# A change to a kernel

A Trainium2 kernel in raw Bass. Each change is traced through the code before it is run; then its result is given, and at the end why.

## The inputs

The reference program's inputs, by name, type and shape:

~~~text
L0_attn_hidden_states: float32 [2, 512, 256]
L0_attn_Wq: float32 [256, 256]
L0_attn_Wk: float32 [256, 256]
L0_attn_Wv: float32 [256, 256]
L0_attn_Wo: float32 [256, 256]
L0_attn_o_norm_w: float32 [16]
L0_ffn_gate_w: float32 [256, 8]
L0_ffn_w_gate: float32 [8, 256, 176]
L0_ffn_w_up: float32 [8, 256, 176]
L0_ffn_w_down: float32 [8, 176, 256]
L0_ffn_sw_gate: float32 [256, 352]
L0_ffn_sw_up: float32 [256, 352]
L0_ffn_sw_down: float32 [352, 256]
L1_attn_Wl: float32 [256, 320]
L1_attn_bl: float32 [320]
L1_attn_Wr: float32 [256, 320]
L1_attn_br: float32 [320]
L1_attn_conv_w: float32 [4, 1, 320]
L1_attn_conv_b: float32 [320]
L1_attn_Wa: float32 [320, 320]
L1_attn_ba: float32 [320]
L1_attn_Wi: float32 [320, 320]
L1_attn_bi: float32 [320]
L1_attn_lam: float32 [320]
L1_attn_Wo: float32 [320, 256]
L1_attn_bo: float32 [256]
L1_ffn_select_weight: float32 [8, 256, 8]
L1_ffn_select_mean_diff: float32 [8, 256]
L1_ffn_imp_center: float32 [8]
L1_ffn_imp_slope: float32 [8]
L1_ffn_lora_update: float32 [8, 256, 8]
L1_ffn_lora_degen: float32 [8, 256, 8]
L1_ffn_bias_w: float32 [8, 256]
L1_ffn_debias_w: float32 [8, 256]
~~~

## The kernel

This version passes the check below. Parts that the changes do not touch are left out, as marked.

~~~python
from contextlib import ExitStack
import numpy as np
import concourse.bass as bass
from concourse import mybir
ALU = mybir.AluOpType
ACT = mybir.ActivationFunctionType
AX = mybir.AxisListType
F32 = mybir.dt.float32
F32R = mybir.dt.float32r
BF16 = mybir.dt.bfloat16
P = 128
B, S, D = 2, 512, 256
T = B * S // P
TB = S // P
KD = D // P
LN_EPS = 1e-5
NEG = -1e30
H, DH, BLK, TOPK = 16, 16, 32, 4
NBLK = S // BLK
GATE_ROW = NBLK + TOPK
HG = 4
# ... lines 22 to 26 left out
CH = ECH + SCH
EROW = E + 8 - EK
HALVES = 2
STEPS = HALVES * CH
# ... lines 31 to 35 left out
SLOTS = 4
HID = 320
HT = -(-HID // P)
# ... lines 39 to 43 left out
def unit_loads(g):
    heads = list(range(HG * g, HG * g + HG))
    loads = [(0, heads), (1, heads[:2]), (1, heads[2:])]
# ... lines 47 to 59 stand in the diff
def spread(ap, axis, n):
    v = ap.unsqueeze(axis)
    shape = list(v.shape)
    shape[axis] = n
    return v.broadcast_to(shape)
# ... lines 65 to 67 left out
    def sb(self, name, shape, dt=F32):
        return self.ctx.enter_context(self.nc.sbuf_tensor(name, shape, dt))
# ... lines 70 to 75 left out
    def link(ins):
        done[0] += 1
        ins.then_inc(sem, 1)
        eng.wait_ge(sem, done[0])
# ... lines 80 to 84 left out
def layer0(nc, a, x1, cst):
    ctx = ExitStack()
    with ctx:
        m = Mem(nc, ctx)
        ident, ident_b = cst["ident"], cst["ident_b"]
        tri = m.sb("tri", [P, 2, P], BF16)
# ... lines 91 to 97 stand in the diff
        biasT = m.sb("biasT", [P, 2, 512], BF16)
        QS = m.sb("QS", [P, H, T * P], BF16)
        KS = m.sb("KS", [P, H, T * P], BF16)
        V = m.sb("V", [P, T, H, 32])
        mx = m.sb("mx", [P, T, H])
        mr = m.sb("mr", [P, 2, TB, H])
        ms = m.sb("ms", [P, T, 3, H], BF16)
# ... lines 105 to 108 left out
        cs = m.sb("cs", [P, T, 64], BF16)
        combT = m.sb("combT", [64, T * P], BF16)
# ... lines 111 to 113 left out
        gates = m.sb("gates", [P, TB - 1, H, GATE_ROW])
        top = m.sb("top", [P, H, 8])
# ... lines 116 to 131 stand in the diff
        sin = early.sb("sin", [P, TB, DH])
        gate_add = early.sb("gate_add", [P, TB, NBLK])
        future = early.sb("future", [P, NBLK])
        headmask = early.sb("headmask", [P, 8, NBLK])
        st = early.sb("st", [P, T, 6])
        mv = early.sb("mv", [P, T, 2])
        ve = early.sb("ve", [P, T])
        rstd = early.sb("rstd", [P, T])
# ... lines 140 to 153 stand in the diff
        msT = m.sb("msT", [48, 2, 512], BF16)
        wo = PT[:, 0, :].rearrange("p (k n) -> p k n", n=D)
        wo_h = m.sb("wo_h", [P, KD, D], F32R)
        wo_l = m.sb("wo_l", [P, KD, D], F32R)
        bank = [m.ps(f"bank{i}") for i in range(8)]
        bank_b = [bank[i][:, :].bitcast(BF16) for i in range(8)]
# ... lines 160 to 163 left out
        sem_wp, sem_wo, sem_const, x_again = (m.sem(n) for n in ("wp_in", "wo_in", "const_in", "x_again"))
# ... lines 165 to 167 left out
        xT_ready, xh_ready, xl_ready = m.sem("xT_ready"), m.sem("xh_ready"), m.sem("xl_ready")
        wph_ready, wpl_ready, woh_ready, wol_ready = (m.sem(n) for n in ("wph", "wpl", "woh", "wol"))
        qk_ready, vg_ready, qk_read, vg_read = (m.sem(n) for n in ("qk_ready", "vg_ready", "qk_read", "vg_read"))
        rope_ready = m.sem("rope_ready")
        qkT_ready, X_ready, H_ready, R1_ready, M_ready, L_ready = (
            m.sem(n) for n in ("qkT_ready", "X_ready", "H_ready", "R1_ready", "M_ready", "L_ready"))
        parts_out = [m.sem(f"parts_out{i}") for i in range(2)]
# ... lines 175 to 177 left out
        kmb_ready, gate_ready, gate_read, bias_ready = (
            m.sem(n) for n in ("kmb_ready", "gate_ready", "gate_read", "bias_ready"))
        biasT_ready, biasT_read, bias_out = m.sem("biasT_ready"), m.sem("biasT_read"), m.sem("bias_out")
        e_in, e_out, comb_ready, combT_ready, combT_read = (
            m.sem(n) for n in ("e_in", "e_out", "comb_ready", "combT_ready", "combT_read"))
        w_in = [m.sem("w_in0"), m.sem("w_in1")]
        wh_ready, wl_ready = m.sem("wh_ready"), m.sem("wl_ready")
        G_ready, U_ready, th_ready, G_read, g_ready, gh_ready, gl_ready, down_done = (
            m.sem(n) for n in ("G_ready", "U_ready", "th_ready", "G_read", "g_ready", "gh_ready", "gl_ready",
# ... lines 187 to 205 left out
        def _(sp):
# ... lines 207 to 209 left out
            sp.dma_start(cst["ident"][:, :], a["c_ident"]).then_inc(cst["ident_in"], 16)
            sp.dma_start(wp[:, :, :], a["w_proj"].rearrange("(k p) n -> p k n", p=P)).then_inc(sem_wp, 16)
            for dst, src in ((cos[:, :, :], a["c_cos"]), (sin[:, :, :], a["c_sin"]),
# ... lines 213 to 215 left out
                             (onorm[:, :], a["L0_attn_o_norm_w"].unsqueeze(0).broadcast_to([P, DH]))):
                sp.dma_start(dst, src).then_inc(sem_const, 16)
            sp.dma_start(KS[R_BIAS:R_ALL, :, :], spread(a["c_kconst"], 1, H)).then_inc(kconst_ready, 16)
            def load_chunk(s):
                c = s % CH
                if s >= 2:
                    sp.wait_ge(wh_ready, s - 1)
                    sp.wait_ge(wl_ready, s - 1)
                sp.dma_start(wr[:, s % 2, :, :], a["w_chunks"][c]).then_inc(w_in[s % 2], 16)
            def stack_bias(b):
                sp.wait_ge(biasT_read, 2 * (b + 1))
                sp.dma_start(bias_dram[b].rearrange("(f p) t -> p f t", p=P),
                             biasT[:, :, :]).then_inc(bias_out, 16)
# ... lines 229 to 237 stand in the diff
                    sp.wait_ge(H_ready, n + 1)
                    sp.wait_ge(M_ready, n + 1)
                    sp.wait_ge(L_ready, n + 1)
                    sp.dma_start(parts_dram[b, which, :, half * P:(half + 1) * P, :].rearrange("l p t -> p l t"),
                                 parts[:, n % 2, :, :]).then_inc(parts_out[n % 2], 16)
                    if half == 0:
                        continue
                    sp.wait_ge(parts_out[0], 16 * (n // 2 + 1))
                    sp.wait_ge(parts_out[1], 16 * (n // 2 + 1))
                    dst, done = ((QS, q_stacked), (KS, k_stacked))[which]
                    for r, pair in enumerate(STACK):
# ... lines 249 to 267 stand in the diff
                        sp.dma_start(QS[R_MAX:R_ALL, :, b * S:(b + 1) * S],
                                     max_dram[b].rearrange("(l h) t -> l h t", l=3)).then_inc(q_stacked[b], 16)
        @block.gpsimd
        def _(pool):
# ... lines 272 to 277 left out
            pool.memset(cs[:, :, :], 0.0).then_inc(init_done, 1)
# ... lines 279 to 284 left out
            pool.tensor_tensor(wp_l[:, :, :], wp[:, :, :], wp_h[:, :, :].bitcast(F32), ALU.subtract).then_inc(wpl_ready, 1)
            def split_chunk(s):
                pool.wait_ge(wh_ready, s + 1)
                if s >= 3:
                    pool.wait_ge(down_done, s - 2)
                pool.tensor_tensor(wl[:, s % 3, :, :], wr[:, s % 2, :, :], wh[:, s % 3, :, :].bitcast(F32),
                                   ALU.subtract).then_inc(wl_ready, 1)
            def inverse_roots(w):
# ... lines 293 to 332 stand in the diff
            act.wait_ge(sem_wp, 16)
            act.copy(wp_h[:, :, :], wp[:, :, :]).then_inc(wph_ready, 1)
            for n in range(2 * B):
                b, c = n // 2, n % 2
                act.wait_ge(xT_ready, n + 1)
                act.copy(xh[:, c, b * S:(b + 1) * S], bank[n][:, :]).then_inc(xh_ready, 1)
            def values(t):
                act.wait_ge(vg_ready, t + 1)
                act.wait_ge(init_done, 1)
# ... lines 342 to 386 stand in the diff
                if v == 0:
                    act.wait_ge(wol_ready, 1)
                for k in (2 * v, 2 * v + 1):
                    u = k // HG
                    n = S - (u % TB) * P
                    act.wait_ge(B_ready, k + 1)
                    if k >= 8:
                        act.wait_ge(PV_done, u - 1)
                    act.activation(PT[:, k % 8, 0:n], bank[k % 2][:, 0:n], ACT.Exp,
                                   scale=float(DH) ** -0.5).then_inc(P_ready, 1)
            for s in range(STEPS):
                act.wait_ge(G_ready, s + 1)
# ... lines 399 to 404 stand in the diff
                slot(s * SLOTS + 1)
                act.wait_ge(g_ready, s + 1)
                if s >= 2:
                    act.wait_ge(down_done, s - 1)
# ... lines 409 to 426 stand in the diff
        @block.vector
        def _(dve):
            link = chain(dve, dve_step)
            for b in range(B):
# ... lines 431 to 438 left out
                dve.tensor_scalar(ve[:, tb], mv[:, tb, 1], LN_EPS, None, ALU.add).then_inc(var_ready, 1)
            for b in range(B):
                dve.wait_ge(rstd_ready, b + 1)
                for t in range(b * TB, (b + 1) * TB):
                    dve.tensor_scalar(xn[:, t, :], x[:, t, :], mv[:, t, 0:1], rstd[:, t:t + 1],
                                      ALU.subtract, ALU.mult).then_inc(xn_ready, 1)
            for n in range(2 * B):
                b, c = n // 2, n % 2
                dve.wait_ge(xh_ready, n + 1)
                dve.tensor_tensor(xl[:, c, b * S:(b + 1) * S], bank[n][:, :],
                                  xh[:, c, b * S:(b + 1) * S].bitcast(F32), ALU.subtract).then_inc(xl_ready, 1)
            dve.wait_ge(sem_const, 16 * 9)
# ... lines 451 to 486 stand in the diff
                    dve.wait_ge(init_done, 1)
                    if b:
# ... lines 489 to 495 stand in the diff
                if i == 0:
                    dve.tensor_copy(bias[:, t, :, :], spread(future[:, :], 1, H)).then_inc(bias_ready, 1)
                    return
                dve.wait_ge(gate_read, b * (TB - 1) + i)
                dve.wait_ge(bias_ready, t)
                for h in range(H):
                    ins = dve.max(top[:, h, :], gates[:, i - 1, h, :])
                link(ins)
                for h in range(H):
                    ins = dve.match_replace(picked[:, h, :], top[:, h, :], gates[:, i - 1, h, :], SENT)
                link(ins)
                dve.tensor_scalar(bias[:, t, :, :], picked[:, :, 0:NBLK], SENT_TEST, NEG, ALU.is_lt,
                                  ALU.mult).then_inc(bias_ready, 1)
            def router_in():
                dve.wait_ge(vg_read, T)
                link(dve.tensor_reduce(rm[:, 0, :], lg[:, :, :], AX.X, ALU.max))
                dve.tensor_tensor(rt[:, 0, :, :], lg[:, :, :], spread(rm[:, 0, :], 2, E), ALU.subtract).then_inc(e_in, 1)
            def router_out():
# ... lines 514 to 529 left out
                dve.tensor_tensor(cs[:, :, 2 * E:3 * E], rt[:, 3, :, :], cs[:, :, E:2 * E],
                                  ALU.subtract).then_inc(comb_ready, 1)
            def head_maxima(k):
# ... lines 533 to 536 left out
                dve.tensor_reduce(mx[:, b * TB + i, heads[0]:heads[-1] + 1],
                                  bank[k % 2][:, 0:len(heads) * n].rearrange("p (h n) -> p h n", n=n),
                                  AX.X, ALU.max).then_inc(A_read, 1)
            def maxima_parts(b):
# ... lines 541 to 546 left out
                dve.tensor_tensor(ms[:, tb, 2, :], mr[:, 1, :, :], ms[:, tb, 1, :],
                                  ALU.subtract).then_inc(max_ready, 1)
            def out_rows(w):
# ... lines 550 to 552 left out
                dve.tensor_copy(oT[:, :], bank[2][:, :]).then_inc(oT_ready, 1)
# ... lines 554 to 562 left out
            def rms_sums(w):
# ... lines 564 to 573 left out
                dve.tensor_scalar(small[:, 1, :, :], small[:, 0, :, :], 1.0 / DH, None, ALU.mult).then_inc(rms_in, 1)
            def rms_scale(w):
                tb, hs = heads_of(w)
                dve.wait_ge(rms_out, w + 1)
                link(dve.tensor_tensor(sq, ob[:, tb, hs, 0:DH], spread(small[:, 2, :, :], 3, DH), ALU.mult))
                dve.tensor_tensor(xn[:, tb, hs.start * DH:hs.stop * DH].rearrange("p t (h d) -> p t h d", d=DH), sq,
# ... lines 580 to 587 stand in the diff
                        maxima_parts(b)
                if out_unit(q, 0) is not None:
                    out_rows(out_unit(q, 0))
                if out_unit(q, 1) is not None:
                    out_tokens(out_unit(q, 1))
                if out_unit(q, 3) is not None:
                    rms_sums(out_unit(q, 3))
                if out_unit(q, 5) is not None:
                    rms_scale(out_unit(q, 5))
# ... lines 597 to 601 left out
            def silu_y(n):
                dve.wait_ge(yth_ready, n + 1)
# ... lines 604 to 622 stand in the diff
                if s >= 1:
                    dve.wait_ge(g_ready, s)
                dve.scalar_tensor_tensor(out=s2[:, :], in0=th[:, :], scalar=1.0, in1=bank[3][:, :],
                                         op0=ALU.add, op1=ALU.mult).then_inc(G_read, 1)
                slot(s * SLOTS)
                dve.wait_ge(U_ready, s + 1)
# ... lines 629 to 632 left out
                if c < ECH:
                    link(dve.scalar_tensor_tensor(out=uv[:, :], in0=s2[:, :], scalar=0.5, in1=bank[4][:, :],
                                                  op0=ALU.mult, op1=ALU.mult))
                    dve.tensor_tensor(gb[:, :], uv[:, :], bank[5][:, :], ALU.mult).then_inc(g_ready, 1)
                else:
                    dve.scalar_tensor_tensor(out=gb[:, :], in0=s2[:, :], scalar=0.5, in1=bank[4][:, :],
# ... lines 639 to 651 stand in the diff
                dve.wait_ge(onh_ready, n + 1)
                part = (slice(None), n % 2, slice((n // 2) * S, (n // 2 + 1) * S))
                dve.tensor_tensor(xl[part], bank[n][:, :], xh[part].bitcast(F32), ALU.subtract).then_inc(onl_ready, 1)
            silu_y(1)
            for t in range(T):
# ... lines 657 to 662 left out
                dve.tensor_tensor(x1[:, t, :], xr[:, t, :], y[:, t, :], ALU.add).then_inc(x1_ready, 1)
        @block.tensor
        def _(pe):
# ... lines 666 to 674 left out
            def project(t):
                pe.wait_ge(xl_ready, 2 * (t // TB + 1))
                if t >= 2:
                    pe.wait_ge(qk_read, t - 1)
                    pe.wait_ge(vg_read, t - 1)
                for c in range(KD):
                    ins = split_matmul(pe, bank[4 + t % 2][:, :], xh[:, c, tokens(t)], xl[:, c, tokens(t)],
                                       wp_h[:, c, 0:512], wp_l[:, c, 0:512], c == 0, c == KD - 1)
                ins.then_inc(qk_ready, 1)
                for c in range(KD):
# ... lines 685 to 737 stand in the diff
                    pe.wait_ge(q_stacked[b], 16 * (len(STACK) + 1))
                    pe.wait_ge(k_stacked[b], 16 * len(STACK))
# ... lines 740 to 746 stand in the diff
                    pe.matmul(out, QS[0:R_MAX, h, b * S + i * P:b * S + (i + 1) * P],
                              KS[0:R_MAX, h, b * S:b * S + n], start=True, stop=False)
                    ins = pe.matmul(out[:, n - P:n], ident_b[:, :], tri[:, 0, :], start=False, stop=True)
                ins.then_inc(A_ready, 1)
            def scores_by_key(k):
                b, g, j = unit_of(k // HG)
# ... lines 753 to 761 left out
                pe.matmul(out[:, 0:n], KS[0:R_ALL, h, b * S + j * P:b * S + (j + 1) * P],
                          QS[0:R_ALL, h, b * S + j * P:(b + 1) * S], start=True, stop=False)
# ... lines 764 to 770 stand in the diff
                ins.then_inc(maxT_ready, 1)
            def values_sum(u):
                b, g, j = unit_of(u)
                q = u // TB
                pe.wait_ge(P_ready, HG * (u + 1))
# ... lines 776 to 779 left out
                for c in range(HG):
                    k = HG * u + c
                    ins = pe.matmul(bank[2][32 * c:32 * (c + 1), j * P:S], V[:, b * TB + j, HG * g + c, :],
                                    PT[:, k % 8, 0:S - j * P], start=(j == 0), stop=(j == TB - 1))
# ... lines 784 to 790 stand in the diff
            def gate_product(s):
# ... lines 792 to 800 left out
            def up_product(s):
# ... lines 802 to 804 left out
                if s >= 1:
                    pe.wait_ge(g_ready, s)
# ... lines 807 to 809 left out
                if c < ECH:
                    if out_unit(s * SLOTS - 1, 1) is not None:
                        pe.wait_ge(ob_ready, out_unit(s * SLOTS - 1, 1) + 1)
                    ins = pe.matmul(bank[5][:, :], ksel[:, c, :], combT[:, part], start=True, stop=True)
                ins.then_inc(U_ready, 1)
            def down(s, k):
# ... lines 816 to 822 left out
                                       wh[:, w, 2, :], wl[:, w, 2, :], c == 0 and o == 0, c == CH - 1, skip=True)
# ... lines 824 to 831 stand in the diff
                        transpose_maxima(b)
                v = q - B_SLOT
                if 0 <= v < B_SLOTS:
                    for k in (2 * v, 2 * v + 1):
                        scores_by_key(k)
                if v > 0 and v * 2 % HG == 0 and v <= B_SLOTS:
                    values_sum(v * 2 // HG - 1)
                if out_unit(q, 1) is not None:
                    transpose_out(out_unit(q, 1))
# ... lines 841 to 846 stand in the diff
                    down(s - 1, 0)
                slot(s * SLOTS + 2)
# ... lines 849 to 858 stand in the diff
                for i in range(TB):
                    ins = pe.transpose(bank[n][:, i * P:(i + 1) * P], xn[:, b * TB + i, c * P:(c + 1) * P], ident[:, :])
# ... lines 861 to 871 left out
def layer1(nc, a, x1, out, cst):
    ctx = ExitStack()
    with ctx:
        m = Mem(nc, ctx)
        ident = cst["ident"]
# ... lines 877 to 896 left out
        xn = m.sb("xn1", [P, T, D])
# ... lines 898 to 915 left out
        w_o = acts[:, 2, 0:HT * D].rearrange("p (k n) -> p k n", n=D)
# ... lines 917 to 928 left out
        bank = [m.ps(f"lbank{i}") for i in range(8)]
# ... lines 930 to 935 left out
        var_ready, rstd_ready, xn_ready, nsq_ready = (sem(n) for n in ("var", "rstd", "xn", "nsq"))
        xT_ready, xh_ready, xl_ready = sem("xT"), sem("xh"), sem("xl")
# ... lines 938 to 943 left out
        L_ready, left_ready, prod_ready, ph_ready, pl_ready, O_ready = (
# ... lines 945 to 956 left out
        def _(sp):
            def load(dst, src, s):
                sp.dma_start(dst, src).then_inc(w_in[s], 16)
# ... lines 960 to 973 left out
            for t in range(T):
                sp.wait_ge(out_ready, t + 1)
                sp.dma_start(dst[:, t, :], o1[t // TB][:, t % TB, :]).then_inc(stored, 16)
            sp.wait_ge(stored, 16 * T)
        @block.gpsimd
        def _(pool):
# ... lines 980 to 986 left out
            for k, (lo, raw, hi) in enumerate(((w_lr_l, w_lr, w_lr_h), (w_ai_l, w_ai, w_ai_h), (w_o_l, w_o, w_o_h))):
                pool.wait_ge(wh_ready, k + 1)
                pool.tensor_tensor(lo[:, :, :], raw, hi[:, :, :].bitcast(F32), ALU.subtract).then_inc(wl_ready, 1)
            def rests_of_u(b):
                for p in range(HT):
                    n = b * HT + p
                    pool.wait_ge(uh_ready, n + 1)
                    pool.tensor_tensor(ul[:, b, p, :], u[:, b, p, :], uh[:, b, p, :].bitcast(F32),
                                       ALU.subtract).then_inc(ul_ready, 1)
            def rests_of_products(b):
                for p in range(HT):
# ... lines 998 to 1000 left out
                    pool.tensor_tensor(pl[:, p, :], drv[:, p, :], ph[:, p, :].bitcast(F32),
                                       ALU.subtract).then_inc(pl_ready, 1)
# ... lines 1003 to 1010 left out
        def _(act):
# ... lines 1012 to 1023 left out
            def convolution_in(b):
                for p in range(HT):
# ... lines 1026 to 1029 left out
                    act.activation(rin[:, n % 2, TAPS - 1:], bank[4 + p][:, :], ACT.Identity,
                                   bias=vec[:, 1, p:p + 1]).then_inc(rin_ready, 1)
                    act.wait_ge(rin_ready, n + 1)
                    act.activation(cv[:, n % 2, :], rin[:, n % 2, 0:S], ACT.Identity, scale=vec[:, 6, p:p + 1],
                                   bias=vec[:, 2, p:p + 1]).then_inc(tap_ready, 1)
# ... lines 1035 to 1038 left out
            def left_gelu(b):
                for p in range(HT):
                    act.wait_ge(L_ready, b * HT + p + 1)
                    act.activation(left[:, b, p, :], bank[p][:, :], ACT.Gelu_apprx_tanh,
                                   bias=vec[:, 0, p:p + 1]).then_inc(left_ready, 1)
            def decays(b):
# ... lines 1045 to 1048 left out
                for p in range(HT):
                    n = b * HT + p
                    act.wait_ge(A_ready, n + 1)
                    act.activation(ta[:, p, :], bank[p][:, :], ACT.Tanh, scale=0.5,
                                   bias=vec2[:, 4, p:p + 1]).then_inc(ta_ready, 1)
                    act.wait_ge(ta_ready, n + 1)
                    act.activation(sqd[:, p, :], ta[:, p, :], ACT.Exp, scale=vec2[:, 7, p:p + 1],
                                   bias=vec2[:, 7, p:p + 1]).then_inc(sqd_ready, 1)
                    act.activation(dec[:, p, :], ta[:, p, :], ACT.Exp, scale=vec2[:, 6, p:p + 1],
                                   bias=vec2[:, 6, p:p + 1]).then_inc(dec_ready, 1)
# ... lines 1059 to 1061 left out
                for p in range(HT):
                    act.wait_ge(I_ready, b * HT + p + 1)
                    act.activation(ti[:, p, :], bank[3 + p][:, :], ACT.Tanh, scale=0.5,
                                   bias=vec2[:, 5, p:p + 1]).then_inc(ti_ready, 1)
# ... lines 1066 to 1413 left out
def program(nc, a, out):
    with ExitStack() as ctx:
        m = Mem(nc, ctx)
        x1 = m.sb("x1", [P, T, D])
        cst = {"ident": m.sb("ident", [P, P]), "ident_b": m.sb("ident_b", [P, P], BF16),
               "ident_in": m.sem("ident_in")}
# ... lines 1420 to 1439 left out
~~~

## The check

Each version is built for the chip and then run in the instruction-level simulator with its race detector on. The run must end, and the outputs must be finite and agree with the reference within bounds. A version can fail by a data race, a semaphore race, a deadlock, NaN or inf, wrong values, a read of memory that it has not written, or a refusal by the build. The simulator fills memory that was never written with NaN and refuses most reads of bytes that still belong to an earlier tile. The race detector takes semaphore waits and drains, with what follows from them, as order. Queue order serves between TensorE's matmuls and transposes, except in the row-tile case below; on another engine it does not order a compute instruction's write after an earlier compute instruction's read, whatever the distance. It also counts as data races, when nothing orders them, two engines on one PSUM bank and 32-partition quadrant, reads included; two matmuls from different row tiles of one tiling mode into one bank and quadrant; and two Pool instructions in which different Q7 cores both read or both write the same 16 partitions, the cores being counted from each operand's start partition. A wait on an engine's compute instruction covers its earlier compute instructions. Most reads of SBUF or PSUM bytes last written under another tensor's name are refused, padding included.

## Change 1, to the kernel above

~~~diff
--- before.py
+++ after.py
@@ -47,13 +47,19 @@
     loads += [(i, [h]) for i in (2, 3) for h in heads]
     return loads
 LOADS = len(unit_loads(0))
+PREP_SLOT = [0, 5]
+GATE_SLOT = [4, 9]
+SELECT_SLOTS = [[4, 5, 6], [14, 18, 22]]
+BIAS_SLOT = [7, 24]
+A_SLOT = 12
 A_SLOTS = B * NG * LOADS // 2
-B_SLOT = A_SLOTS + 2
+MAX_SLOTS = [A_SLOT + A_SLOTS // B, A_SLOT + A_SLOTS]
+B_SLOT = A_SLOT + A_SLOTS + 2
 B_SLOTS = B * NG * TB * HG // 2
+UNIT_SLOTS = TB * HG // 2
+SLOT_END = B_SLOT + B_SLOTS + 2
+WO_STEP = 6
 YTH_STEP = (B_SLOT + B_SLOTS // 2) // SLOTS + 2
-UNIT_SLOTS = TB * HG // 2
-MAX_SLOTS = [A_SLOTS // B, A_SLOTS]
-BIAS_STEP = TB - 1
 def out_unit(q, lag):
     v = q - B_SLOT - UNIT_SLOTS - lag
     return v // UNIT_SLOTS if v >= 0 and v % UNIT_SLOTS == 0 and v // UNIT_SLOTS < B * NG else None
@@ -91,7 +97,7 @@
         ksel = m.sb("ksel", [64, ECH, P], BF16)
         onorm = m.sb("onorm", [P, DH])
         mhalf = m.sb("mhalf", [P, P])
-        xn = x1
+        x = xn = x1
         xh = m.sb("xh", [P, KD, T * P], F32R)
         xl = m.sb("xl", [P, KD, T * P], F32R)
         bias = m.sb("bias", [P, T, H, NBLK], BF16)
@@ -116,16 +122,16 @@
         picked = m.sb("picked", [P, H, GATE_ROW])
         early_ctx = ExitStack()
         early = Mem(nc, early_ctx)
-        x = early.sb("x", [P, T, D])
-        wp = early.sb("wp", [P, KD, 776])
         wp_h = early.sb("wp_h", [P, KD, 776], F32R)
         wp_l = early.sb("wp_l", [P, KD, 776], F32R)
-        rot_a = early.sb("rot_a", [P, 512])
-        rot_b = early.sb("rot_b", [P, 512])
-        qkr = early.sb("qkr", [P, TB, 512])
+        rot_b = early.sb("rot_b", [P, 2, 512])
+        rot_a = early.sb("rot_a", [P, 2, 512])
+        wp = early.sb("wp", [P, KD, 776])
+        qkr = early.sb("qkr", [P, T, 512])
         X = early.sb("X", [P, 4, 512])
-        R1 = wp[:, :, 0:512]
-        parts = early.sb("parts", [P, 2, 3, 512], BF16)
+        R1 = rot_a
+        parts = (wp[:, :, :].rearrange("p k n -> p (k n)")[:, 0:1536].bitcast(BF16)
+                 .rearrange("p (i l t) -> p i l t", i=2, l=3))
         km = early.sb("km", [P, 4, NBLK])
         kmb = early.sb("kmb", [P, 4, 8, NBLK])
         cos = early.sb("cos", [P, TB, DH])
@@ -140,14 +146,14 @@
         rpick = early.sb("rpick", [P, T, EROW])
         rtop = early.sb("rtop", [P, T, 8])
         early_ctx.close()
-        PT = m.sb("PT", [P, 8, 512])
-        oT = m.sb("oT", [P, 512])
         th = m.sb("th", [P, 512])
         s2 = m.sb("s2", [P, 512])
         uv = m.sb("uv", [P, 512])
         gb = m.sb("gb", [P, 512])
         gh = m.sb("gh", [P, 2, 512], F32R)
         gl = m.sb("gl", [P, 2, 512], F32R)
+        PT = m.sb("PT", [P, 8, 512])
+        oT = m.sb("oT", [P, 512])
         y = m.sb("y", [P, T, D])
         ob = m.sb("ob", [P, T, H, DH + 1])
         small = m.sb("small", [P, 3, TB, HG])
@@ -229,9 +235,7 @@
                 sp.wait_ge(bias_out, 16 * (b + 1))
                 sp.dma_start(QS[R_BIAS:R_MAX, :, b * S:(b + 1) * S],
                              bias_dram[b].rearrange("(h n) t -> n h t", n=NBLK)).then_inc(q_stacked[b], 16)
-            load_chunk(0)
-            load_chunk(1)
-            for b in range(B):
+            def stack_parts(b):
                 for k in range(4):
                     n = 4 * b + k
                     which, half = k // 2, k % 2
@@ -249,19 +253,23 @@
                         sp.dma_start(dst[r * DH:(r + 1) * DH, :, b * S:(b + 1) * S],
                                      parts_dram[b, which, pair[which]].rearrange("(h d) t -> d h t", d=DH)
                                      ).then_inc(done[b], 16)
-                if b == 0:
+            for s in range(STEPS):
+                load_chunk(s)
+                if s == 2:
+                    stack_parts(0)
+                if s == 3:
                     stack_bias(0)
-            sp.wait_ge(combT_read, 1)
-            sp.dma_start(wo[:, :, :], a["w_o"].rearrange("(k p) n -> p k n", p=P)).then_inc(sem_wo, 16)
-            for s in range(2, STEPS):
-                load_chunk(s)
-                if s == BIAS_STEP + 3:
+                    stack_parts(1)
+                if s == 4:
+                    sp.wait_ge(U_ready, 1)
+                    sp.dma_start(wo[:, :, :], a["w_o"].rearrange("(k p) n -> p k n", p=P)).then_inc(sem_wo, 16)
+                if s == BIAS_SLOT[1] // SLOTS + 3:
                     stack_bias(1)
-                if s == (B_SLOT + B_SLOTS // 2) // SLOTS + 5:
+                if s == (B_SLOT + B_SLOTS // 2) // SLOTS + 4:
                     sp.wait_ge(PV_done, NG * TB)
                     sp.dma_start(xr, a["x"].rearrange("(t p) d -> p t d", p=P)).then_inc(x_again, 16)
                 for b in range(B):
-                    if s == MAX_SLOTS[b] // SLOTS + 4:
+                    if s == MAX_SLOTS[b] // SLOTS + 3:
                         sp.wait_ge(maxT_read, b + 1)
                         sp.dma_start(max_dram[b], msT[:, b, :]).then_inc(max_out, 16)
                         sp.wait_ge(max_out, 16 * (b + 1))
@@ -293,40 +301,41 @@
                 pool.wait_ge(rms_in, w + 1)
                 pool.tensor_tensor(small[:, 2, :, :], small[:, 1, :, :],
                                    mhalf[:, 0:TB * HG].rearrange("p (i h) -> p i h", h=HG), ALU.pow).then_inc(rms_out, 1)
-            def third_parts(b):
-                for k in range(4):
-                    n = 4 * b + k
-                    pool.wait_ge(M_ready, n + 1)
-                    pool.wait_ge(R1_ready, n + 1)
-                    if n >= 2:
-                        pool.wait_ge(parts_out[n % 2], 16 * (n // 2))
-                    pool.tensor_tensor(parts[:, n % 2, 2, :], R1[:, n % 2, :], parts[:, n % 2, 1, :],
-                                       ALU.subtract).then_inc(L_ready, 1)
+            def slot(q):
+                for b in range(B):
+                    if PREP_SLOT[b] <= q < PREP_SLOT[b] + 4:
+                        n = 4 * b + q - PREP_SLOT[b]
+                        pool.wait_ge(M_ready, n + 1)
+                        pool.wait_ge(R1_ready, n + 1)
+                        if n >= 2:
+                            pool.wait_ge(parts_out[n % 2], 16 * (n // 2))
+                        pool.tensor_tensor(parts[:, n % 2, 2, :], R1[:, n % 2, :], parts[:, n % 2, 1, :],
+                                           ALU.subtract).then_inc(L_ready, 1)
+                if out_unit(q, 4) is not None:
+                    inverse_roots(out_unit(q, 4))
+            split_chunk(0)
             for t in range(T):
                 pool.wait_ge(qk_read, t + 1)
-                if t >= TB:
-                    pool.wait_ge(qkT_ready, 4)
-                pool.tensor_tensor(qkr[:, t % TB, :], rot_a[:, :], rot_b[:, :],
+                pool.tensor_tensor(qkr[:, t, :], rot_a[:, t % 2, :], rot_b[:, t % 2, :],
                                    ALU.add).then_inc(rope_ready, 1)
-                if t == TB - 1:
-                    third_parts(0)
-            third_parts(1)
-            split_chunk(0)
             for s in range(STEPS):
                 if s + 1 < STEPS:
                     split_chunk(s + 1)
+                slot(s * SLOTS)
+                slot(s * SLOTS + 1)
                 pool.wait_ge(gh_ready, s + 1)
                 if s >= 2:
                     pool.wait_ge(down_done, s - 1)
                 pool.tensor_tensor(gl[:, s % 2, :], gb[:, :], gh[:, s % 2, :].bitcast(F32),
                                    ALU.subtract).then_inc(gl_ready, 1)
-                if s == 1:
+                if s == WO_STEP:
                     pool.wait_ge(woh_ready, 1)
                     pool.tensor_tensor(wo_l[:, :, :], wo[:, :, :], wo_h[:, :, :].bitcast(F32),
                                        ALU.subtract).then_inc(wol_ready, 1)
-                for q in range(s * SLOTS, (s + 1) * SLOTS):
-                    if out_unit(q, 4) is not None:
-                        inverse_roots(out_unit(q, 4))
+                slot(s * SLOTS + 2)
+                slot(s * SLOTS + 3)
+            for q in range(STEPS * SLOTS, SLOT_END):
+                slot(q)
             inverse_roots(B * NG - 1)
         @block.scalar
         def _(act):
@@ -342,45 +351,45 @@
                 vg = bank[6 + t % 2]
                 act.copy(V[:, t, :, 0:DH], vg[:, 0:D].rearrange("p (h d) -> p h d", d=DH))
                 act.copy(lg[:, t, :], vg[:, D:D + E]).then_inc(vg_read, 1)
-            def first_parts(b):
-                for k in range(4):
-                    n = 4 * b + k
-                    act.wait_ge(X_ready, n + 1)
-                    if n >= 2:
-                        act.wait_ge(parts_out[n % 2], 16 * (n // 2))
-                    act.copy(parts[:, n % 2, 0, :], X[:, n % 4, :]).then_inc(H_ready, 1)
-                    act.wait_ge(R1_ready, n + 1)
-                    act.copy(parts[:, n % 2, 1, :], R1[:, n % 2, :]).then_inc(M_ready, 1)
             def split_chunk(s):
                 act.wait_ge(w_in[s % 2], 16 * (s // 2 + 1))
                 if s >= 3:
                     act.wait_ge(down_done, s - 2)
                 act.copy(wh[:, s % 3, :, :], wr[:, s % 2, :, :]).then_inc(wh_ready, 1)
             def bias_rows(b):
-                for f in range(2):
-                    act.wait_ge(biasT_ready, 4 if b else f + 1)
-                    src = bank_b[2][:, f * 512:(f + 1) * 512] if b else bank_b[6 + f][:, 0:512]
-                    if b:
-                        act.wait_ge(bias_out, 16)
-                    act.copy(biasT[:, f, :], src).then_inc(biasT_read, 1)
-            for t in range(TB):
+                act.wait_ge(biasT_ready, b + 1)
+                if b:
+                    act.wait_ge(bias_out, 16)
+                act.copy(biasT[:, :, :].rearrange("p f t -> p (f t)"), bank_b[2][:, :]).then_inc(biasT_read, 1)
+            split_chunk(0)
+            for t in range(T):
                 values(t)
-            first_parts(0)
-            for t in range(TB, T):
-                values(t)
-            bias_rows(0)
             act.wait_ge(e_in, 1)
             act.activation(rt[:, 1, :, :], rt[:, 0, :, :], ACT.Exp).then_inc(e_out, 1)
-            first_parts(1)
-            split_chunk(0)
-            act.wait_ge(combT_ready, 1)
-            act.copy(combT[:, :], bank_b[6][0:64, :]).then_inc(combT_read, 1)
             def half_silu(n):
                 act.wait_ge(PV_done, NG * TB)
                 act.wait_ge(y_read, 2 * (n + 1))
                 act.activation(yth[:, n * TB:(n + 1) * TB, :], y[:, n * TB:(n + 1) * TB, :], ACT.Tanh,
                                scale=0.5).then_inc(yth_ready, 1)
             def slot(q):
+                for b in range(B):
+                    if PREP_SLOT[b] <= q < PREP_SLOT[b] + 4:
+                        k = q - PREP_SLOT[b]
+                        n = 4 * b + k
+                        act.wait_ge(qkT_ready, n + 1)
+                        if b:
+                            act.wait_ge(gate_ready, 1)
+                            act.wait_ge(kmb_ready, 2)
+                            act.wait_ge(R1_ready, 4)
+                        act.copy(X[:, k, :], bank[n % 2][:, :]).then_inc(X_ready, 1)
+                        if n >= 2:
+                            act.wait_ge(parts_out[n % 2], 16 * (n // 2))
+                        act.wait_ge(X_ready, n + 1)
+                        act.copy(parts[:, n % 2, 0, :], X[:, k, :]).then_inc(H_ready, 1)
+                        act.wait_ge(R1_ready, n + 1)
+                        act.copy(parts[:, n % 2, 1, :], R1[:, n % 2, :]).then_inc(M_ready, 1)
+                    if q == BIAS_SLOT[b]:
+                        bias_rows(b)
                 v = q - B_SLOT
                 if not 0 <= v < B_SLOTS:
                     return
@@ -399,6 +408,9 @@
                 if s >= 1:
                     act.wait_ge(G_read, s)
                 act.activation(th[:, :], bank[3][:, :], ACT.Tanh, scale=0.5).then_inc(th_ready, 1)
+                if s == 0:
+                    act.wait_ge(combT_ready, 1)
+                    act.copy(combT[:, :], bank_b[6][0:64, :]).then_inc(combT_read, 1)
                 slot(s * SLOTS)
                 if s + 1 < STEPS:
                     split_chunk(s + 1)
@@ -409,18 +421,19 @@
                 act.copy(gh[:, s % 2, :], gb[:, :]).then_inc(gh_ready, 1)
                 slot(s * SLOTS + 2)
                 slot(s * SLOTS + 3)
-                if s == 1:
+                if s == WO_STEP:
                     act.wait_ge(sem_wo, 16)
                     act.copy(wo_h[:, :, :], wo[:, :, :]).then_inc(woh_ready, 1)
-                if s == BIAS_STEP:
-                    bias_rows(1)
                 for b in range(B):
                     if s == (MAX_SLOTS[b] + 1) // SLOTS:
                         act.wait_ge(maxT_ready, b + 1)
                         act.copy(msT[:, b, :], bank_b[2][0:48, 0:512]).then_inc(maxT_read, 1)
                 if s == YTH_STEP:
                     half_silu(0)
-            half_silu(1)
+            for q in range(STEPS * SLOTS, SLOT_END):
+                slot(q)
+                if q == STEPS * SLOTS + 1:
+                    half_silu(1)
             for n in range(2 * B):
                 act.wait_ge(onT_ready, n + 1)
                 act.copy(xh[:, n % 2, (n // 2) * S:(n // 2 + 1) * S], bank[n][:, :]).then_inc(onh_ready, 1)
@@ -451,36 +464,33 @@
             def rotate(t):
                 i = t % TB
                 dve.wait_ge(qk_ready, t + 1)
-                if t:
-                    dve.wait_ge(rope_ready, t)
+                if t >= 2:
+                    dve.wait_ge(rope_ready, t - 1)
                 qk = bank[4 + t % 2][:, :].rearrange("p (h s e) -> p h s e", s=2, e=DH // 2)
-                rb = rot_b[:, :].rearrange("p (h s e) -> p h s e", s=2, e=DH // 2)
-                dve.tensor_tensor(rot_a[:, :].rearrange("p (h d) -> p h d", d=DH),
+                rb = rot_b[:, t % 2, :].rearrange("p (h s e) -> p h s e", s=2, e=DH // 2)
+                dve.tensor_tensor(rot_a[:, t % 2, :].rearrange("p (h d) -> p h d", d=DH),
                                   bank[4 + t % 2][:, :].rearrange("p (h d) -> p h d", d=DH),
                                   spread(cos[:, i, :], 1, 2 * H), ALU.mult)
                 dve.tensor_tensor(rb[:, :, 0, :], qk[:, :, 1, :], spread(sin[:, i, 0:DH // 2], 1, 2 * H), ALU.mult)
                 dve.tensor_tensor(rb[:, :, 1, :], qk[:, :, 0, :], spread(sin[:, i, DH // 2:DH], 1, 2 * H),
                                   ALU.mult).then_inc(qk_read, 1)
-            def key_means_and_rests(b):
-                for k in range(4):
-                    n = 4 * b + k
-                    dve.wait_ge(qkT_ready, n + 1)
-                    if n >= 4:
-                        dve.wait_ge(gate_ready, 1)
-                        dve.wait_ge(H_ready, n - 3)
-                    dve.tensor_copy(X[:, k, :], bank[k][:, :]).then_inc(X_ready, 1)
-                    dve.wait_ge(H_ready, n + 1)
-                    if n >= 2:
-                        dve.wait_ge(L_ready, n - 1)
-                    dve.tensor_tensor(R1[:, n % 2, :], X[:, k, :], parts[:, n % 2, 0, :],
-                                      ALU.subtract).then_inc(R1_ready, 1)
-                    if k >= 2:
-                        w = 2 * b + k - 2
-                        link(dve.tensor_reduce(km[:, w, :], X[:, k, :].rearrange("p (n e) -> p n e", e=BLK),
-                                               AX.X, ALU.add))
-                        dve.scalar_tensor_tensor(out=kmb[:, w, :, :], in0=spread(km[:, w, :], 1, 8),
-                                                 scalar=1.0 / BLK, in1=headmask[:, :, :], op0=ALU.mult,
-                                                 op1=ALU.mult).then_inc(kmb_ready, 1)
+            def key_means_and_rest(b, k):
+                n = 4 * b + k
+                dve.wait_ge(X_ready, n + 1)
+                dve.wait_ge(H_ready, n + 1)
+                if n >= 2:
+                    dve.wait_ge(L_ready, n - 1)
+                else:
+                    dve.wait_ge(rope_ready, T)
+                dve.tensor_tensor(R1[:, n % 2, :], X[:, k, :], parts[:, n % 2, 0, :],
+                                  ALU.subtract).then_inc(R1_ready, 1)
+                if k >= 2:
+                    w = 2 * b + k - 2
+                    link(dve.tensor_reduce(km[:, w, :], X[:, k, :].rearrange("p (n e) -> p n e", e=BLK),
+                                           AX.X, ALU.add))
+                    dve.scalar_tensor_tensor(out=kmb[:, w, :, :], in0=spread(km[:, w, :], 1, 8),
+                                             scalar=1.0 / BLK, in1=headmask[:, :, :], op0=ALU.mult,
+                                             op1=ALU.mult).then_inc(kmb_ready, 1)
             def gates_in(b):
                 for i in range(1, TB):
                     dve.wait_ge(gate_ready, b + 1)
@@ -489,7 +499,7 @@
                         dve.wait_ge(bias_ready, TB)
                     o = (i - 1) % 2 * H * NBLK
                     dve.tensor_tensor(gates[:, i - 1, :, 0:NBLK],
-                                      bank[4 + (i - 1) // 2][:, o:o + H * NBLK].rearrange("p (h n) -> p h n", n=NBLK),
+                                      bank[(i - 1) // 2][:, o:o + H * NBLK].rearrange("p (h n) -> p h n", n=NBLK),
                                       spread(gate_add[:, i, :], 1, H), ALU.add).then_inc(gate_read, 1)
             def select(t):
                 b, i = t // TB, t % TB
@@ -580,8 +590,18 @@
                                   onorm[:, :].unsqueeze(1).unsqueeze(1).broadcast_to([P, TB, HG, DH]),
                                   ALU.mult).then_inc(on_ready, 1)
             def slot(q):
-                if q < A_SLOTS:
-                    for k in (2 * q, 2 * q + 1):
+                for b in range(B):
+                    if PREP_SLOT[b] <= q < PREP_SLOT[b] + 4:
+                        key_means_and_rest(b, q - PREP_SLOT[b])
+                    if q == GATE_SLOT[b]:
+                        gates_in(b)
+                    for i in range(1, TB):
+                        if q == SELECT_SLOTS[b][i - 1]:
+                            if i == 1:
+                                select(b * TB)
+                            select(b * TB + i)
+                if A_SLOT <= q < A_SLOT + A_SLOTS:
+                    for k in (2 * (q - A_SLOT), 2 * (q - A_SLOT) + 1):
                         head_maxima(k)
                 for b in range(B):
                     if q + 1 == MAX_SLOTS[b]:
@@ -604,19 +624,10 @@
                 half = y[:, n * TB:(n + 1) * TB, :]
                 link(dve.scalar_tensor_tensor(out=half, in0=yth[:, n * TB:(n + 1) * TB, :], scalar=1.0, in1=half,
                                               op0=ALU.add, op1=ALU.mult))
-            for t in range(TB):
-                rotate(t)
-            key_means_and_rests(0)
-            for t in range(TB, T):
+            for t in range(T):
                 rotate(t)
             router_in()
-            gates_in(0)
-            for t in range(TB):
-                select(t)
-            key_means_and_rests(1)
             router_out()
-            gates_in(1)
-            select(TB)
             for s in range(STEPS):
                 c = s % CH
                 dve.wait_ge(th_ready, s + 1)
@@ -639,13 +650,13 @@
                                              op0=ALU.mult, op1=ALU.mult).then_inc(g_ready, 1)
                 for q in range(s * SLOTS + 1, (s + 1) * SLOTS):
                     slot(q)
-                if s < TB - 1:
-                    select(TB + 1 + s)
                 if s == CH:
                     take_y(0)
                 if s == YTH_STEP + 1:
                     silu_y(0)
             take_y(1)
+            for q in range(STEPS * SLOTS, SLOT_END):
+                slot(q)
             rms_sums(B * NG - 1)
             rms_scale(B * NG - 1)
             for n in range(2 * B):
@@ -685,53 +696,48 @@
                     ins = split_matmul(pe, bank[6 + t % 2][:, 0:264], xh[:, c, tokens(t)], xl[:, c, tokens(t)],
                                        wp_h[:, c, 512:776], wp_l[:, c, 512:776], c == 0, c == KD - 1)
                 ins.then_inc(vg_ready, 1)
-            def transpose_qk(b):
-                pe.wait_ge(rope_ready, (b + 1) * TB)
-                pe.wait_ge(xl_ready, 2 * B)
-                for k in range(4):
-                    if b:
-                        pe.wait_ge(X_ready, k + 1)
-                    for i in range(TB):
-                        ins = pe.transpose(bank[k][:, i * P:(i + 1) * P], qkr[:, i, k * P:(k + 1) * P], ident[:, :])
-                    ins.then_inc(qkT_ready, 1)
+            def transpose_qk(b, k):
+                n = 4 * b + k
+                if k == 0:
+                    pe.wait_ge(rope_ready, (b + 1) * TB)
+                if b and k < 2:
+                    pe.wait_ge(gate_read, TB - 1)
+                if n >= 2:
+                    pe.wait_ge(X_ready, n - 1)
+                for i in range(TB):
+                    ins = pe.transpose(bank[n % 2][:, i * P:(i + 1) * P], qkr[:, b * TB + i, k * P:(k + 1) * P],
+                                       ident[:, :])
+                ins.then_inc(qkT_ready, 1)
             def block_gates(b):
                 pe.wait_ge(kmb_ready, 2 * (b + 1))
-                pe.wait_ge(qk_read, T)
-                if b:
-                    pe.wait_ge(gate_read, TB - 1)
+                pe.wait_ge(X_ready, 4 * (b + 1))
                 for i in range(1, TB):
                     for f in range(2):
                         o = (i - 1) % 2 * H * NBLK + f * P
-                        ins = pe.matmul(bank[4 + (i - 1) // 2][:, o:o + P], X[:, f, i * P:(i + 1) * P],
+                        ins = pe.matmul(bank[(i - 1) // 2][:, o:o + P], X[:, f, i * P:(i + 1) * P],
                                         kmb[:, 2 * b + f, :, :], start=True, stop=True)
                 ins.then_inc(gate_ready, 1)
             def transpose_bias(b):
                 pe.wait_ge(bias_ready, (b + 1) * TB)
+                if b:
+                    pe.wait_ge(biasT_read, 1)
+                for f in range(2):
+                    for i in range(TB):
+                        ins = pe.transpose(bank_b[2][:, f * 512 + i * P:f * 512 + (i + 1) * P],
+                                           bias[:, b * TB + i, f * 8:(f + 1) * 8, :], ident_b[:, :])
+                ins.then_inc(biasT_ready, 1)
+            def transpose_comb():
                 pe.wait_ge(sem_const, 16 * 9)
-                pe.wait_ge(vg_read, T)
-                for f in range(2):
-                    out = bank_b[2][:, f * 512:(f + 1) * 512] if b else bank_b[6 + f][:, 0:512]
-                    for i in range(TB):
-                        ins = pe.transpose(out[:, i * P:(i + 1) * P],
-                                           bias[:, b * TB + i, f * 8:(f + 1) * 8, :], ident_b[:, :])
-                    ins.then_inc(biasT_ready, 1)
-            for t in range(TB):
+                pe.wait_ge(comb_ready, 1)
+                for t in range(T):
+                    ins = pe.transpose(bank_b[6][0:64, t * P:(t + 1) * P], cs[:, t, :], ident_b[:, :])
+                ins.then_inc(combT_ready, 1)
+                pe.wait_ge(combT_read, 1)
+            for t in range(T):
                 project(t)
-            transpose_qk(0)
-            for t in range(TB, T):
-                project(t)
-            block_gates(0)
-            transpose_bias(0)
-            transpose_qk(1)
-            block_gates(1)
-            pe.wait_ge(comb_ready, 1)
-            pe.wait_ge(biasT_read, 2)
-            for t in range(T):
-                ins = pe.transpose(bank_b[6][0:64, t * P:(t + 1) * P], cs[:, t, :], ident_b[:, :])
-            ins.then_inc(combT_ready, 1)
-            pe.wait_ge(combT_read, 1)
-            pe.wait_ge(X_ready, 8)
-            pe.wait_ge(gate_read, B * (TB - 1))
+            pe.wait_ge(xl_ready, 2 * B)
+            pe.wait_ge(qk_read, T)
+            pe.wait_ge(vg_read, T)
             def scores_by_query(k):
                 b, g, r = k // (NG * LOADS), k // LOADS % NG, k % LOADS
                 if g == 0 and r == 0:
@@ -740,7 +746,9 @@
                     pe.wait_ge(kconst_ready, 16)
                 i, heads = unit_loads(g)[r]
                 n = (i + 1) * P
-                if k >= 2:
+                if k < 2:
+                    pe.wait_ge(gate_read, B * (TB - 1))
+                else:
                     pe.wait_ge(A_read, k - 1)
                 for o, h in enumerate(heads):
                     out = bank[k % 2][:, o * n:(o + 1) * n]
@@ -764,7 +772,7 @@
                 pe.matmul(out[:, 0:P], ident_b[:, :], tri[:, 1, :], start=False, stop=True).then_inc(B_ready, 1)
             def transpose_maxima(b):
                 pe.wait_ge(max_ready, b + 1)
-                pe.wait_ge(biasT_read, 4)
+                pe.wait_ge(biasT_read, 2)
                 for i in range(TB):
                     ins = pe.transpose(bank_b[2][0:48, i * P:(i + 1) * P],
                                        ms[:, b * TB + i, :, :].rearrange("p l h -> p (l h)"), ident_b[:, :])
@@ -784,7 +792,7 @@
                 ins.then_inc(PV_done, 1)
             def transpose_out(q):
                 pe.wait_ge(oT_ready, q + 1)
-                pe.wait_ge(g_ready, (B_SLOT + (q + 1) * UNIT_SLOTS) // SLOTS + 1)
+                pe.wait_ge(g_ready, min((B_SLOT + (q + 1) * UNIT_SLOTS) // SLOTS + 1, STEPS))
                 for i in range(TB):
                     ins = pe.transpose(bank[5][:, i * P:(i + 1) * P], oT[:, i * P:(i + 1) * P], ident[:, :])
                 ins.then_inc(oTT_ready, 1)
@@ -824,8 +832,15 @@
                 if k:
                     ins.then_inc(down_done, 1)
             def slot(q):
-                if q < A_SLOTS:
-                    for k in (2 * q, 2 * q + 1):
+                for b in range(B):
+                    if PREP_SLOT[b] <= q < PREP_SLOT[b] + 4:
+                        transpose_qk(b, q - PREP_SLOT[b])
+                    if q == GATE_SLOT[b]:
+                        block_gates(b)
+                    if q == BIAS_SLOT[b]:
+                        transpose_bias(b)
+                if A_SLOT <= q < A_SLOT + A_SLOTS:
+                    for k in (2 * (q - A_SLOT), 2 * (q - A_SLOT) + 1):
                         scores_by_query(k)
                 for b in range(B):
                     if q == MAX_SLOTS[b] + 1:
@@ -841,6 +856,8 @@
             for s in range(STEPS):
                 gate_product(s)
                 slot(s * SLOTS)
+                if s == 0:
+                    transpose_comb()
                 up_product(s)
                 slot(s * SLOTS + 1)
                 if s >= 1:
@@ -849,10 +866,10 @@
                 if s >= 1:
                     down(s - 1, 1)
                 slot(s * SLOTS + 3)
-                if s == BIAS_STEP:
-                    transpose_bias(1)
             down(STEPS - 1, 0)
             down(STEPS - 1, 1)
+            for q in range(STEPS * SLOTS, SLOT_END):
+                slot(q)
             for n in range(2 * B):
                 b, c = n // 2, n % 2
                 pe.wait_ge(on_ready, (b + 1) * NG)
~~~

### Trace

1. Hunks in order.
 - Constants: PREP, GATE, SELECT, BIAS and A_SLOT; MAX_SLOTS and B_SLOT move later.
 - `x = xn = x1`: the input shares x1.
 - Early buffers: reordered; rot_a/rot_b doubled, qkr holds T tiles, R1 = rot_a, parts lie in wp.
 - Late buffers: th..gl now come before PT and oT.
 - SP: stack_parts becomes a function; load, stack_parts, stack_bias and wo are reordered.
 - Pool: third parts move into slots; qkr is written per t.
 - Act: X copies, H, M and bias_rows move into slots; bias_rows makes one copy over bank 2; combT moves to step 0; tail slots are added.
 - DVE: rotate is double-buffered; rests, gates and selects move into slots; gates are read from banks 0 and 1.
 - PE: transpose_qk uses banks 0 and 1 per k; transpose_bias uses bank 2 with one increment; transpose_maxima waits `biasT_read, 2`; transpose_comb moves to step 0.

2. `x = xn = x1`. The normalise writes xn over x, in place. Could it overtake the statistics' reads on DVE? It waits `rstd_ready, b + 1`, and the statistics end in an increment of var_ready. The producer of rstd is in left-out lines, but it needs var. No fault is visible.

3. Early and late addresses, from the start of the early region. T = 8. wp_h 0-6208, wp_l 6208-12416, rot_b 12416-16512, rot_a 16512-20608, wp 20608-26816, qkr 26816-43200, X 43200-51392. Late: th 0-2048, s2 to 4096, uv to 6144, gb to 8192, gh to 12288, gl to 16384, PT to 32768, oT to 34816, y to 43008.

4. Does gl, written by Pool in step 0, hit rot_b while Pool's rope add may still read it? Pool waits `gh_ready, 1`. gh follows `g_ready, 1`, which DVE produces after its slot(0), and there `dve.wait_ge(rope_ready, T)` stands before the first R1. So all eight rope adds are complete. th, s2, uv, gb and gh lie over wp_h and wp_l; th follows `G_ready`, which PE produces after all projections. That closes it.

5. R1 over rot_a: n = 0 and 1 wait `rope_ready, T`; n = 2 waits L_ready 1 and n = 7 waits L_ready 6, and each L follows M. Both readers of the reused half are then finished. The parts area ends at 20608 + 6144 = 26752, inside wp; its first write follows qkT_ready, hence the projections that used the split weights.

6. wo = PT[:, 0] is 16384-18432, over the end of rot_b and R1[0]. SP loads it at s = 4, after stack_parts(1) has waited H, M and L to 8. The bytes would be free by then, provided that SP reaches s = 4.

7. rotate: t = 2 waits rope_ready 1 and t = 7 waits 6, so half t % 2 is free. Pool writes a separate qkr tile for each t, so the removed wait on qkT_ready is not needed.

8. PSUM banks 0 and 1: transpose_qk at n = 2 waits X_ready 1, and n = 5 waits X_ready 4. block_gates waits X_ready 4, then writes banks 0, 0, 1 for i = 1, 2, 3; batch 1's k = 0 and 1 wait gate_read 3. The trades are guarded. X for batch 1 waits gate_ready 1, kmb_ready 2 and R1_ready 4, which cover PE, the key means and the rests.

9. biasT_read. bias_rows formerly ran `for f in range(2)` with an increment each, two per batch. It now makes one copy, `act.copy(biasT[:, :, :].rearrange("p f t -> p (f t)"), bank_b[2][:, :]).then_inc(biasT_read, 1)`, so 1 after batch 0 and 2 after batch 1. Do all waits follow the new count? transpose_bias(1) waits 1. transpose_maxima went from 4 to 2. The third is in stack_bias, before the hunk at 229 and in no hunk: `sp.wait_ge(biasT_read, 2 * (b + 1))`. stack_bias(0) still asks for 2, stack_bias(1) for 4.

10. Where could the second increment come from? Only from bias_rows(1) at BIAS_SLOT[1] = 24, step 6. It first does `act.wait_ge(bias_out, 16)`. bias_out is incremented by stack_bias(0)'s DMA, which SP issues only after its wait for 2. That is a closed cycle: SP waits for biasT_read 2, Act waits for bias_out 16.

11. SP by hand.
 - s = 0, 1: loads.
 - s = 2: wh and wl at 1, load, then stack_parts(0), fed by slots 0 to 3 in step 0.
 - s = 3: wh and wl at 2 come from step 0; load_chunk(3), then stack_bias(0).
 
 Act reaches slot 7 in step 1, where the loop over b runs bias_rows(0) first: biasT_ready 1 follows the four selects of slots 4 to 6. biasT_read becomes 1. SP needs 2 and stays.

12. Act never even reaches slot 24. In slot 7, b = 1 gives k = 2, n = 6, and Act waits `parts_out[0], 16 * 3` = 48. Parts DMAs n = 0 and 2 gave 32; n = 4 is issued by stack_parts(1), which stands after stack_bias(0) on SP. Act stops there. Pool in slot 7 waits for M_ready 7, DVE for H_ready 7, and PE runs on until its own waits stop it. No other printed line raises biasT_read.

13. Does anything fail before this? rot, R1, parts, gl and the gate banks are closed by steps 4 to 8. transpose_comb writes bank 6 after `comb_ready`, and PE has waited `vg_read, T`, so the last vg reads are past. Act copies combT in step 0 before slot(0), while PE's slot(0) comes before transpose_comb; DVE's router_out precedes its slots, so comb_ready does not depend on Act's slot. PE's transpose_qk(0, 0) does not wait on Act's slot(0) either. No cycle arises in step 0.

14. Weighing: the stale wait in stack_bias is met on every schedule, in step 1 of the expert loop. Tail slots, the later wo read and score banks come after it. The forecast is a hang with SP at biasT_read 2 and Act at parts_out[0] 48.

Verdict before the run: it deadlocks (chance of passing: 2 in 100).

### Result

The version deadlocked.

~~~text
DeadlockException: Deadlock detected!
simulate(): machine quiescent with 5 timeline(s) still parked — deadlock:
  Core 0: SP waits for ACT, ACT waits for SP.
  Core 0: SP is stuck at I-107 (DMACopy, kernel.py:233): biasT_read (Sem142) is 1 and must be >= 2. ACT I-648 (TensorCopy, kernel.py:363) would add 1, but comes 36 instructions after I-593, where ACT is stuck.
  Core 0: ACT is stuck at I-593 (EventSemaphore, just before kernel.py:388): parts_out0 (Sem130) is 32 and must be >= 48. SP I-113 (DMACopy, kernel.py:245) would add 16, but comes 3 instructions after I-107, where SP is stuck; 1 more instruction would add to it.
  Core 0: DVE is stuck at I-1530 (EventSemaphore, just before kernel.py:485): H_ready (Sem126) is 6 and must be >= 7. ACT I-594 (TensorCopy, kernel.py:388) would add 1, but comes 1 instruction after I-593, where ACT is stuck; 1 more instruction would add to it.
  Core 0: PE is stuck at I-2609 (EventSemaphore, just before kernel.py:717): kmb_ready (Sem137) is 2 and must be >= 4. DVE I-1534 (TensorScalarPtr, kernel.py:491) would add 1, but comes 3 instructions after I-1530, where DVE is stuck; 1 more instruction would add to it.
  Core 0: PL is stuck at I-299 (EventSemaphore, just before kernel.py:312): M_ready (Sem128) is 6 and must be >= 7. ACT I-596 (TensorCopy, kernel.py:390) would add 1, but comes 2 instructions after I-593, where ACT is stuck; 1 more instruction would add to it.
~~~

## Trying a fix

Steps 9 to 12 found it: SP at biasT_read 1 of 2 is the untouched wait in `stack_bias`, ACT at parts_out0 32 of 48 is slot 7's n = 6; DVE, PE and PL wait behind ACT. The repair must ask for one increment per batch, as `bias_rows` now gives.

~~~diff
--- before.py
+++ after.py
@@ -230,5 +230,5 @@
                 sp.dma_start(wr[:, s % 2, :, :], a["w_chunks"][c]).then_inc(w_in[s % 2], 16)
             def stack_bias(b):
-                sp.wait_ge(biasT_read, 2 * (b + 1))
+                sp.wait_ge(biasT_read, b + 1)
                 sp.dma_start(bias_dram[b].rearrange("(f p) t -> p f t", p=P),
                              biasT[:, :, :]).then_inc(bias_out, 16)
~~~

The single copy fills both halves of biasT before its increment, so a count of b + 1 covers all that the DMA reads. SP then passes to stack_parts(1) and feeds parts_out0 its 48. The other two waits on biasT_read already use the new counts. The risk is a second fault that the early hang hid, in the later parts, the wo load at s = 4, the score banks or the tail slots, much of which rests on left-out lines. Chance of passing: 66 in 100.

The patched version passed the check.

The pass confirms that the stale count was the only fault the check finds. It does not show how the patched version, which was not run on a chip, behaves there. The patch cures the fault: at `b + 1` the DMA still follows the one copy that fills both halves of biasT. It gives up no overlap and no part of the change. The other place is `bias_rows`, raising the count by two per batch, with PE's two waits raised to match.

## Why change 1 failed

A wait for at least a count must ask for a count that shows the needed work to be done, and that the increments can reach without work that itself needs the waiter. In the passing kernel the loop over f gave two increments per batch, which met the wait in `stack_bias`. A chip would hang too: the Trainium skill on debugging hangs names unsatisfiable semaphore waits as a cause.

The trace in hindsight. The forecast was right. Step 9 decided it by recounting the increments against the wait that no hunk touches. Step 10 gave the cycle through `bias_out`, and step 12 correctly moved ACT's actual stop earlier, to the wait on `parts_out[0]`. The message confirms both stops.

The deciding steps 9, 10 and 12 hold. Step 2 rests on left-out lines for the rstd producer. The first run settles that nothing stopped the version before this hang. The buffer and bank reuse of steps 3 to 8 stands unaltered in the patched version, whose pass shows no race or wrong value there under the check. The trace named no second fault, and none showed.

To carry over. When a change alters how often a semaphore is incremented, for example by merging several copies into one, recount every wait on that semaphore, including those on lines outside the diff. Then check whether the increment that an old wait still expects lies behind work that needs the waiter.
